# A change to a kernel

A Trainium2 kernel in raw Bass. Each change is traced through the code before it is run; then its result is given, and at the end why.

## The inputs

The reference program's inputs, by name, type and shape:

~~~text
x: float32 [8, 512, 256]
cond_256: float32 [8, 64]
cond_64: float32 [8, 64]
mask_SxS_bk1: bool [512, 512]
L0_cond_Wq: float32 [256, 256]
L0_cond_Wk: float32 [256, 256]
L0_cond_Wv: float32 [256, 256]
L0_cond_Wo: float32 [256, 256]
L0_cond_rms_scale: float32 [256]
L0_cond_Wc: float32 [512, 64]
L0_cond_bc: float32 [512]
L1_cond_rms_w: float32 [256]
L1_cond_wg_W: float32 [256, 8]
L1_cond_wg_b: float32 [8]
L1_cond_gg_W: float32 [64, 8]
L1_cond_gg_b: float32 [8]
L1_cond_W1: float32 [8, 256, 512]
L1_cond_b1: float32 [8, 512]
L1_cond_W2: float32 [8, 512, 512]
L1_cond_b2: float32 [8, 512]
L1_cond_W3: float32 [8, 512, 256]
L1_cond_b3: float32 [8, 256]
L2_cond_input_basis: float32 [64, 256]
L2_cond_mode_to_rank: float32 [64, 64]
L2_cond_output_basis: float32 [64, 256]
L3_cond_q_right: float32 [4, 64]
L3_cond_spectral_gate: float32 [1, 1, 1, 64]
~~~

## The kernel

This version passes the check below. Parts that the changes do not touch are left out, as marked.

~~~python
import numpy as np
from contextlib import ExitStack
import concourse.bass as bass
import concourse.mybir as mybir
F32 = mybir.dt.float32
F32R = mybir.dt.float32r
BF16 = mybir.dt.bfloat16
U8 = mybir.dt.uint8
I32 = mybir.dt.int32
U32 = mybir.dt.uint32
ALU = mybir.AluOpType
ACT = mybir.ActivationFunctionType
AX = mybir.AxisListType
P = 128
B, S, E = 8, 512, 256
H = 16
D = E // H
C = 64
NX = 8
M = 512
KT = E // P
ST = S // P
NT = B * ST
GH = 4
NG = H // GH
GROUPS = B * NG
PARTS = 3
PAIRS = [(0, 0), (1, 0), (0, 1), (1, 1), (0, 2), (2, 0)]
KQ = len(PAIRS) * D
STACK_STEPS = 3
MASKED = -7.0 * 2.0 ** 125
SHIFTS = 2
FLOOR = -1.0e38
TW = 256
TT = TW // P
TOPK = 2
NTILES = B * S * TOPK // TW + NX - 1
REGION = B * S + TW
NULL_ROW = NX * REGION
LOST_ROW = NULL_ROW + TW
RW = E + 2
KB = 64
BETA = 3
HT = M // P
CW = 512
NS, NL = 5, 4
QD = E // 4
W_COLS = ((0, KT * M), (KT * M, (KT + HT) * M), ((KT + HT) * M, (KT + HT) * M + HT * E))
W_ALL = W_COLS[2][1]
B_ALL = 2 * HT + E
CHUNKS = NX * W_ALL // CW
CHUNK_BUFFERS = 3
WARM = 12
KNOWN = B - 2
EARLY = (KNOWN * S * TOPK - NX * (TW - 1)) // TW
LATE = NTILES - EARLY
assert EARLY % 2 == 0
HALVES = EARLY // 2, (LATE + 1) // 2
TABLE_PARTS = 4
class Signal:
    def __init__(self, sem, events, step=1):
        self.sem, self.value, n = sem, {}, 0
        for event in events:
            n += step
            self.value[event] = n
    def at(self, event):
        return self.sem, self.value[event]
class Count:
    def __init__(self, sem, stages):
        self.sem, self.value, self.n, total = sem, {}, 0, 0
        for stage, steps in stages:
            total += steps
            self.value[stage] = total
    def at(self, stage, before=0):
        return self.sem, self.value[stage] - before
class Queue:
    def __init__(self, engine):
        self.engine, self.seen = engine, {}
    def wait_ge(self, sem, value):
        if value > self.seen.get(sem.name, 0):
            self.seen[sem.name] = value
            self.engine.wait_ge(sem, value)
# ... lines 83 to 88 left out
    for _ in range(6):
# ... lines 90 to 94 left out
    for _ in range(6):
# ... lines 96 to 103 left out
    for _ in range(4):
# ... lines 105 to 123 left out
    for _ in range(4):
# ... lines 125 to 184 left out
def attention_order(out):
    def project_steps(b):
        return [("project", b, qk, half) for qk in range(2) for half in range(2)]
    def value_steps(b):
        steps = [("project_v", b, st) for st in range(ST)]
        for n in reversed(range(STACK_STEPS)):
            steps.insert(n + 1, ("stack", b, n))
        return steps
    def finish_steps(b):
        return [("project_o", b, st) for st in range(ST)] + [("chain", b)]
    chains, todo, rests, parted = [], [], [], []
    def work_off():
        step = todo.pop(0)
        if step[0] == "chain":
            chains.append(chain(step[1], out))
        else:
            out.append(step)
            if step[0] == "project":
                rests.append(("rest",) + step[1:])
        if todo and todo[0][0] == "stack":
            work_off()
    for half in range(2):
        for qk in range(2):
            step = ("project", 0, qk, half)
            out.extend((step, ("rest",) + step[1:], ("part",) + step[1:]))
        for qk, part in ((0, 0), (0, 1), (1, 0), (0, 2), (1, 1), (1, 2)):
# ... lines 211 to 216 left out
    for i in range(GROUPS + 3):
# ... lines 218 to 224 left out
        for k in range(ST):
# ... lines 226 to 228 left out
            for n in range(GH):
# ... lines 230 to 253 left out
                if (i < GROUPS or i < GROUPS + 2 and n % 2) and chains and next(chains[0], chains) is chains:
                    chains.pop(0)
            if k == 1 and 0 <= i - 1 < GROUPS:
                out.append(("maxima_rows", i - 1))
            n, step = divmod((i - 1) * ST + k, 2)
            for name, c in ((("store_chunk", n - 2), ("split_chunk", n - 1), ("fetch_chunk", n)), ())[step]:
                if 0 <= c < CHUNKS:
                    out.append((name, c))
            if k == 3 and i == GROUPS - NG // 2:
                out.append(("first_weights",))
            for _ in range(2 if len(todo) > 12 else 1):
                if todo:
                    work_off()
    out.extend(todo)
    return chains
def expert_order(out, side, later):
    def fetch(layer, j):
        if j < NTILES:
            out.append(("fetch_weights", layer, j))
    def fetch_rows(j):
        if j < NTILES:
            out.append(("fetch_rows", j))
    def add_output(j, tt):
        if j >= 0:
            out.append(("add", j, tt))
    def small_step(matrix):
        if next(later, out) is out and matrix:
            next(side, out)
    out.append(("experts",))
    fetch_rows(0)
    for j in range(2):
        for layer in range(3):
            fetch(layer, j)
        fetch_rows(j + 1)
    for j in range(3, NS):
        fetch_rows(j)
    out.append(("quaternions",))
    out.append(("turn", 0))
    for m in range(HT):
        out.append(("layer1", 0, m))
        small_step(False)
    fetch(0, 2)
    out.append(("turn", 1))
    for j in range(NTILES):
        for m in range(HT):
            out.append(("layer2", j, m))
            small_step(m % 2)
        fetch(1, j + 2)
        add_output(j - 1, TT - 1)
        for m in range(HT):
            if j + 1 < NTILES:
                out.append(("layer1", j + 1, m))
            small_step(m % 2 == 0)
        fetch(0, j + 3)
        for tt in range(TT):
            out.append(("layer3", j, tt))
            small_step(tt == 0)
        fetch(2, j + 2)
        if j:
# ... lines 313 to 320 left out
        for step in ("ranked", "mixed", "combined"):
            out.extend(((step, b), (step, b + 1)))
def final_order(out):
# ... lines 324 to 327 left out
    for b in range(B):
# ... lines 329 to 334 left out
        out.append(("store", b))
def stages(order, name):
    return [tuple(at) for step, *at in order if step == name]
def build(nc, d, out):
    with ExitStack() as ctx:
        _build(nc, ctx, d, out)
def _build(nc, ctx, d, out):
    V, A, G, T = nc.vector, nc.scalar, nc.gpsimd, nc.tensor
    first, second, third = [], [], []
    side = []
    pieces = matrices(side)
    class Writer:
        def __init__(self):
            self.order = first
        def append(self, step):
            self.order.append(step)
        def extend(self, steps):
            self.order.extend(steps)
    writer = Writer()
    def piece_by_piece():
        for _ in pieces:
            writer.extend(side)
            side.clear()
            yield
        writer.extend(side)
        side.clear()
    def later(chains):
        for rest in chains:
            yield from rest
        for st in range(ST):
            writer.append(("project_o", B - 1, st))
            yield
        yield from chain(B - 1, writer)
    chains = attention_order(writer)
    writer.order = second
    expert_order(writer, piece_by_piece(), later(chains))
    final_order(third)
    order = first + second + third
    phase = ExitStack()
    def sb(name, shape, dt=F32):
        return phase.enter_context(nc.sbuf_tensor(name, shape, dt))
    def lasting(name, shape, dt=F32):
        return ctx.enter_context(nc.sbuf_tensor(name, shape, dt))
    bank = [ctx.enter_context(nc.psum_tensor(f"bank{i}", [P, 512], F32)) for i in range(8)]
# ... lines 379 to 387 left out
    with nc.sbuf_tensor("stacks0", [P, 2, H, S], BF16) as stacks0:
        pass
    w0 = lasting("w0", [P, W_ALL // CW, 2, CW], F32R)
    with ExitStack() as before:
        x2T = [before.enter_context(nc.sbuf_tensor(f"x2T{i}", [P, KT, S], F32)) for i in range(2)]
        fin = [before.enter_context(nc.sbuf_tensor(f"fin{i}", [P, ST, E], F32)) for i in range(2)]
        x2b = [before.enter_context(nc.sbuf_tensor(f"x2b{i}", [P, ST, E], F32)) for i in range(NL)]
# ... lines 395 to 417 left out
    ranks = lasting("ranks", [P, 2 * ST, NX])
    run = [lasting(f"run{i}", [P, ST + 1, NX]) for i in range(2)]
    idx = [lasting(f"idx{i}", [P, TOPK, ST], U32) for i in range(2)]
    tb = lasting("tb", [P, 8, NX])
    tbi = lasting("tbi", [P, NX], I32)
    ends = lasting("ends", [P, NX], I32)
    tj = lasting("tj", [P, 2, LATE, NX])
    tv = lasting("tv", [P, 5, LATE])
    loaded = lasting("loaded", [P, NTILES + 2])
    identb = sb("identb", [P, P], BF16)
    wqk = sb("wqk", [P, 2, KT, E])
    wv = sb("wv", [P, KT, E])
    mneg = sb("mneg", [P, 2, ST, S], BF16)
    xT = [sb(f"xT{i}", [P, KT, S]) for i in range(2)]
    parts = [sb(f"parts{i}", [P, 2, PARTS, S], BF16) for i in range(2)]
    rest = [sb(f"rest{i}", [P, S]) for i in range(2)]
    qst = [stacks0[:, 0], sb("qst1", [P, H, S], BF16)]
    kst = [stacks0[:, 1], sb("kst1", [P, H, S], BF16)]
    vaug = [sb(f"vaug{i}", [P, ST, H, D + 1]) for i in range(2)]
    junk = [sb(f"junk{i}", [P, S], BF16) for i in range(2)]
    rowmax = [sb(f"rowmax{i}", [P, GH, ST]) for i in range(2)]
    m2 = [sb(f"m2_{i}", [P, ST, P], BF16) for i in range(2)]
    mrow = [sb(f"mrow{i}", [GH * SHIFTS, S], BF16) for i in range(2)]
    pt = [sb(f"pt{i}", [P, S]) for i in range(12)]
    turned = [sb(f"turned{i}", [P, 16, 32]) for i in range(2)]
    rden = [sb(f"rden{i}", [P, 16]) for i in range(2)]
    oT = [sb("oT0", [P, NG // 2, S]), oT_last]
    mask8 = osb[:, :, :].rearrange("p s e -> p (s e)").bitcast(U8).rearrange("p (a s t) -> p a s t", a=2, s=ST)
    condS = sb("condS", [C + 1, B])
    condw = sb("condw", [C, 3, B])
    before_rows = [a[:, :, :].rearrange("p s c -> p (s c)") for a in xw]
    wc, rmsb, modulations = before_rows[0][0:C + 1, 0:2 * E], before_rows[1][0:B, 0:E], before_rows[1][0:B, E:3 * E]
    w_parts = [sb(f"w_parts{i}", [P, 2, CW], F32R) for i in range(CHUNK_BUFFERS)]
    phase.close()
    w = [w0, sb("w1", [P, W_ALL // CW, 2, CW], F32R)]
    biases = [sb(f"biases{i}", [P, B_ALL]) for i in range(NS)]
    rows = [sb(f"rows{i}", [P, TT, RW]) for i in range(NS)]
    full = [sb(f"full{i}", [P, TW]) for i in range(4)]
    rowsT = [[sb(f"rowsT{i}_{n}", [P, KT, TW], F32R) for n in range(2)] for i in range(2)]
    hid1 = [[sb(f"hid1_{i}_{n}", [P, HT, TW], F32R) for n in range(2)] for i in range(2)]
    hid2 = [[sb(f"hid2_{i}_{n}", [P, HT, TW], F32R) for n in range(2)] for i in range(2)]
    yout = [sb(f"yout{i}", [P, TT, E]) for i in range(2)]
    quat = sb("quat", [P, KT, E])
    obm = sb("obm", [KB, E])
    basis = sb("basis", [P, E])
    ab = [sb(f"ab{i}", [P, KT, E]) for i in range(B)]
    rcob = [sb(f"rcob{i}", [P, 2, E]) for i in range(2)]
    ctx.enter_context(phase)
    scratch = [a[:, :, :].rearrange("p k e -> p (k e)") for a in ab]
    w_flat = [a[:, :, :, :].rearrange("p c n x -> p (c n x)") for a in w]
    x2T_hi, x2T_lo = ([a[:, n * KT * S:(n + 1) * KT * S].rearrange("p (k s) -> p k s", k=KT) for a in w_flat] for n in range(2))
    ab_hi, ab_lo = ([a[:, 2 * KT * S + n * KT * E:2 * KT * S + (n + 1) * KT * E] for a in w_flat] for n in range(2))
    x_dram, xT_dram = d["x"], d["xT"]
    split_dram = nc.dram_tensor("split_parts", (B, 2, PARTS, H // 8 * P, S), BF16, kind="Internal").ap()
    modulation_dram = nc.dram_tensor("modulations", (B, 2 * E), F32, kind="Internal").ap()
    x2_dram = nc.dram_tensor("x2", (B * S + TW, E), F32, kind="Internal").ap()
    split_weights = nc.dram_tensor("split_weights", (NX, P, W_ALL // CW, 2, CW), U32, kind="Internal").ap()
    routed = nc.dram_tensor("routed", (LOST_ROW + P, RW), F32, kind="Internal").ap()
    def sem(name):
        return ctx.enter_context(nc.semaphore(name))
    def signal(name, events, step=1):
        return Signal(sem(name), events, step)
    def of(name):
        return stages(order, name)
    projects, rows_at, cols_at = of("project"), of("row"), of("col")
    b_st = [(b, st) for b in range(B) for st in range(ST)]
    projected = signal("projected", projects)
    v_projected = signal("v_projected", of("project_v"))
# ... lines 486 to 504 left out
    exped = signal("exped", cols_at)
# ... lines 506 to 520 left out
    max_found = signal("max_found", rows_at)
# ... lines 522 to 525 left out
    PICKS = {"gate_max": 1, "gate_norm": 2, "pick": 2, "picked": 2, "index": 1}
# ... lines 527 to 529 left out
    TABLE = 3 + 7 + 1, 3, 4, 6
    tables = Count(sem("tables"), [(s, TABLE[s[2]] + ((0, 0, 0, 5), (2, 0, 0, 0))[s[1]][s[2]]) for s in order if s[0] == "table"])
    MATRIX = {"gram": 2, "eliminate": 3, "norm": 3, "unit": 1,
              "gate_quat": 1, "right": 4, "left": 2, "spread": 4, "basis_copy": 1, "basis_quat": 5, "basis_done": 1,
              "ranked": 1, "combined": 1}
    ROOT = (1,) + (4,) * BETA
    ORTHOGONAL = (2,) + ROOT[1:] + (3, 2)
    def matrix_steps(s):
        if s[0] in ("orthogonalise", "root"):
            return ORTHOGONAL[s[1]] if s[0] == "orthogonalise" else ROOT[s[2]]
        return MATRIX[s[0]] - (s[0] == "left" and s[2] == 0)
# ... lines 541 to 548 left out
    padded = sem("padded")
    constants_made = sem("constants_made")
    lows = signal("lows", projects)
    max_split = Count(sem("max_split"), [(at, SHIFTS) for at in of("split_maxima")])
    rows_second = signal("rows_second", of("normalised"))
    CHOICE = {"logits": 2, "gate_max": 1, "gate_norm": 1, "pick": 3, "picked": 2, "count": 1, "ranks": 7, "slot": 1, "index": 3}
# ... lines 555 to 557 left out
    ROOTED = {"shift_rows": 1, "residual": 2 + 4 * BETA, "normalised": 1, "root_x1": 2 + 4 * BETA}
# ... lines 559 to 582 left out
    CONSTANTS = 23
    CHANGED = 2 * NTILES
    N_ENDS = NX
    N_SMALL, N_COND, N_WO, N_QUAT = 10, 4, 2 * GH, 5
    PREPARED = 1 + KT + 3
    misc_stages = ("project", "project_v", "modulation", "maxima_rows", "project_o", "turn_x1", "gate", "place", "gram",
                   "eliminate", "turn", "mixed", "combined", "turn_x2")
    misc_users = [s for s in order if s[0] in misc_stages]
    misc_place = {s: n for n, s in enumerate(misc_users)}
    col_place = {at: n for n, at in enumerate(cols_at)}
    row_place = {at: n for n, at in enumerate(rows_at)}
    project_place = {at: n for n, at in enumerate(projects)}
    hidden_users = [s for s in second + third if s[0] in ("layer1", "layer2", "last")]
    hidden_place = {s: n for n, s in enumerate(hidden_users)}
    outs_place = {at: n for n, at in enumerate(of("layer3"))}
    def evicted(step):
        name, *at = step
        at = tuple(at)
        if name in ("gram", "eliminate", "combined"):
            return matrix.at(step, 1 if name == "gram" else 0)
        return {"project": rests, "project_v": v_ready, "modulation": gains, "maxima_rows": max_rows, "project_o": o_ready,
                "turn_x1": x1T_ready, "gate": logits_ready, "place": ranks_ready, "mixed": mixed_ready, "turn": rows_split,
                "turn_x2": x2T_whole, "last": summed}[name].at(at)
    def misc_bank(step):
        n = misc_place[step]
        return bank[6 + n % 2], n >= 2 and evicted(misc_users[n - 2])
    def hidden_bank(step):
        n = hidden_place[step]
        if n < 4:
            return bank[n], False
        name, *at = hidden_users[n - 4]
        freed = summed.at(tuple(at)) if name == "last" else rectified.at((int(name[-1]), *at))
        return bank[n % 4], freed
    LAST_GROUP = GROUPS - 1
    def chunk_stored(c):
        return dma_split[c % CHUNK_BUFFERS], 16 * (c // CHUNK_BUFFERS + 1)
    def layer_loaded(layer, j):
        return dma_layer[layer][j % 2], 16 * (j // 2 + 1 + (j % 2 == 0))
    def biases_loaded(j):
        return dma_biases[j % NS], 16 * (j // NS + 1)
    def weights_of(j, layer, a, b):
        chunk, first = divmod(W_COLS[layer][0] + a, CW)
        return [w[j % 2][:, chunk, n, first:first + b - a] for n in range(2)]
    def last_product(layer, j):
        return multiplied[layer].at((j, (HT, HT, TT)[layer] - 1))
    def stacks_loaded(queue, b, half):
        if b == 0:
            queue.wait_ge(dma_first[half], 2 * 16 * len(PAIRS))
        else:
            for qk in range(2):
                queue.wait_ge(dma_stack[qk], 16 * len(PAIRS) * b)
    def last_col(b):
        return col_scored.at((b * NG + NG - 1, ST - 1, GH - 1))
    def weighed_all(gi):
        return weighed.at((gi, ST - 1))
# ... lines 638 to 640 left out
    def wide(a):
        return a.unsqueeze(2).to_broadcast([P, ST, NX])
    oh, eq = (gt[:, 4], gt[:, 5]), gt[:, 3]
    def serial(queue, count):
        def step(op, *args, **kw):
            if count.n:
                queue.wait_ge(count.sem, count.n)
            op(*args, **kw).then_inc(count.sem, 1)
            count.n += 1
        return step
    def first_guess(step, O, y, v):
        step(O.tensor_scalar, y.bitcast(I32), v.bitcast(I32), -0.5, float(0x5f3759df), ALU.mult, ALU.add)
    def better_guess(step, O, y, v, tmp):
        step(O.tensor_tensor, tmp, y, y, ALU.mult)
        step(O.tensor_tensor, tmp, tmp, v, ALU.mult)
        step(O.tensor_scalar, tmp, tmp, -0.5, 1.5, ALU.mult, ALU.add)
        step(O.tensor_tensor, y, y, tmp, ALU.mult)
    def inverse_rms(step, O, sums):
        step(O.tensor_scalar, sums[:, 1], sums[:, 0], 1.0 / E, 1e-6, ALU.mult, ALU.add)
        first_guess(step, O, sums[:, 3], sums[:, 1])
        for _ in range(BETA):
            better_guess(step, O, sums[:, 3], sums[:, 1], sums[:, 2])
    def attention_over(queue):
        queue.wait_ge(*max_found.at((LAST_GROUP, GH - 1, ST - 1)))
        queue.wait_ge(*weighed_all(LAST_GROUP))
        queue.wait_ge(*normal.at((LAST_GROUP,)))
        for c in range(CHUNKS - CHUNK_BUFFERS, CHUNKS):
            queue.wait_ge(*chunk_stored(c))
    def sync_program(engine):
        sp = Queue(engine)
        start = nc.sync.dma_start
        def load_x(b):
            if b >= 2:
                sp.wait_ge(*v_projected.at((b - 2, ST - 1)))
            start(xT[b % 2][:, :, :], xT_dram[:, b * S:(b + 1) * S].rearrange("(k p) s -> p k s", p=P)).then_inc(dma_x[b % 2], 16)
        def load_gain(b):
            if b >= 2:
                sp.wait_ge(*rooted.at(("normalised", b - 2)))
            sp.wait_ge(dma_modulations, 16)
            start(gain_shift[b % 2][:, :], modulation_dram[b:b + 1].to_broadcast([P, 2 * E])).then_inc(dma_gain[b % 2], 16)
        def load_xin(b):
            if b >= 2:
                sp.wait_ge(*rooted.at(("normalised", b - 2)))
                sp.wait_ge(*rows_second.at((b - 2,)))
            start(xin[b % 2][:, :, :], x_dram[b * S:(b + 1) * S, :].rearrange("(j p) e -> p j e", p=P)).then_inc(dma_xin[b % 2], 16)
        start(wqk[:, 0], d["WqT"].rearrange("(k p) e -> p k e", p=P)).then_inc(dma_w[0], 16)
        load_x(0)
        start(wqk[:, 1], d["WkT"].rearrange("(k p) e -> p k e", p=P)).then_inc(dma_w[1], 16)
        start(wv[:, :, :], d["WvT"].rearrange("(k p) e -> p k e", p=P)).then_inc(dma_wv, 16)
        start(mask8[:, 0], d["mask"].rearrange("(j p) t -> p j t", p=P)).then_inc(dma_masks, 16)
        start(mask8[:, 1], d["maskT"].rearrange("(j p) t -> p j t", p=P)).then_inc(dma_masks, 16)
        load_x(1)
        for name, *at in order:
            if name == "send":
                qk, half, part = at
                sp.wait_ge(*(high, middle, lows)[part].at((0, qk, half)))
                for r, pair in enumerate(PAIRS):
                    if pair[qk] == part:
                        start((qst, kst)[qk][0][r:KQ:len(PAIRS), half * (H // 2):(half + 1) * (H // 2), :],
                              parts[qk][:, half, part, :]).then_inc(dma_first[half], 16)
            elif name == "part" and at[0]:
                b, qk, half = at
                sp.wait_ge(*lows.at((b, qk, half)))
                start(split_dram[b, qk][:, half * P:(half + 1) * P, :].rearrange("n p s -> p n s"),
                      parts[qk][:, half]).then_inc(dma_parts[qk], 16)
# ... lines 706 to 735 left out
            elif name == "prepare":
                sp.wait_ge(constants_made, CONSTANTS)
                start(routed[NULL_ROW:NULL_ROW + TW, :].rearrange("(t p) c -> p t c", p=P), empty[:, :, :]).then_inc(dma_pad, 16)
                start(x2_dram[B * S:, :].rearrange("(t p) c -> p t c", p=P), empty[:, :, 0:E]).then_inc(dma_pad, 16)
            elif name == "maxima_rows":
# ... lines 741 to 746 left out
            elif name == "pads":
                sp.wait_ge(*gate_pool.at(("ranks", B - 1)))
                for x in range(NX):
                    row = nc.sync.value_load(ends[0:1, x:x + 1], min_val=0, max_val=NULL_ROW - TW)
                    start(routed[bass.ds(row, TW), :].rearrange("(t p) c -> p t c", p=P), empty[:, :, :]).then_inc(dma_ends, 16)
            elif name == "fetch_chunk":
                c, = at
# ... lines 754 to 763 left out
            elif name == "first_weights":
# ... lines 765 to 767 left out
                for layer, (a, z) in enumerate(W_COLS):
                    start(w[0][:, a // CW:z // CW].bitcast(U32), split_weights[0, :, a // CW:z // CW]).then_inc(dma_layer[layer][0], 16)
            elif name == "modulation":
                sp.wait_ge(*gains.at(()))
# ... lines 772 to 777 left out
                if at[0] == 0:
                    load_xin(1)
            elif name == "normalised":
                b, = at
                sp.wait_ge(*rooted.at(("normalised", b)))
                start(x2_dram[b * S:(b + 1) * S, :].rearrange("(j p) e -> p j e", p=P), xw[0][:, :, 0:E]).then_inc(dma_x1, 16)
                if b + 2 < B:
                    load_xin(b + 2)
                    load_gain(b + 2)
            elif name == "experts":
                attention_over(sp)
                sp.wait_ge(dma_pad, 32)
            elif name == "fetch_weights":
                layer, j = at
                sp.wait_ge(*tables.at(("table", int(j >= EARLY), TABLE_PARTS - 1)))
                if j >= 2:
                    sp.wait_ge(*last_product(layer, j - 2))
                elif j == 0:
                    sp.wait_ge(dma_layer[layer][0], 16)
                a, z = W_COLS[layer]
                expert = nc.sync.value_load(table[0:1, NTILES + j:NTILES + j + 1], min_val=0, max_val=NX - 1)
                other = nc.sync.value_load(table[0:1, CHANGED + j:CHANGED + j + 1], min_val=0, max_val=1)
                start(w[j % 2][:, a // CW:z // CW].rearrange("p c n x -> p (c n x)").bitcast(U32),
                      split_weights[bass.ds(expert, 1), :, a // CW:z // CW].rearrange("e p c n x -> p (e c n x)"),
                      cond=other).then_inc(dma_layer[layer][j % 2], 16)
            elif name == "fetch_rows":
                j, = at
# ... lines 805 to 810 left out
                if j >= NS:
                    sp.wait_ge(dma_add, 16 * TT * (j - NS + 1))
                row = nc.sync.value_load(table[0:1, j:j + 1], min_val=0, max_val=NULL_ROW)
                start(rows[n][:, :, :], routed[bass.ds(row, TW), :].rearrange("(t p) c -> p t c", p=P)).then_inc(dma_rows[n], 16)
                expert = nc.sync.value_load(table[0:1, NTILES + j:NTILES + j + 1], min_val=0, max_val=NX - 1)
                start(biases[n][:, :], d["biases"][bass.ds(expert, 1)].rearrange("e p c -> p (e c)")).then_inc(dma_biases[n], 16)
            elif name == "quaternions":
                start(scratch[0], d["cond"].rearrange("b c -> (b c)").unsqueeze(0).to_broadcast([P, B * C])).then_inc(dma_quat, 16)
                start(scratch[1][:, 0:E], d["q_right"].rearrange("b c -> (b c)").unsqueeze(0).to_broadcast([P, E])).then_inc(dma_quat, 16)
                start(scratch[1][:, E:E + QD], d["gate"].unsqueeze(0).to_broadcast([P, QD])).then_inc(dma_quat, 16)
                start(basis[0:KB, :], d["input_basis"]).then_inc(dma_quat, 16)
                start(obm[:, :], d["output_basis"]).then_inc(dma_quat, 16)
            elif name == "fetch_x2":
                b, = at
                sp.wait_ge(dma_add, 16 * TT * NTILES)
                sp.wait_ge(*matrix.at(("basis_done",)))
                if b >= NL:
# ... lines 828 to 835 left out
    def tensor_program(engine):
        pe = Queue(engine)
        def take(bank_and_signal):
            ps, freed = bank_and_signal
            if freed:
                pe.wait_ge(*freed)
            return ps
        def products(ps, weights, factors):
            for k, (w, x) in enumerate(zip(weights, factors)):
                for n, (p, q) in enumerate(((0, 0), (0, 1), (1, 0))):
                    product = T.matmul(ps, w[p], x[q], start=(k == 0 and n == 0), stop=(k == len(weights) - 1 and n == 2))
            return product
        def side_stage(step):
            name, *at = step
            if name == "gram":
                ps = take(misc_bank(step))
                pe.wait_ge(dma_small, 16 * N_SMALL)
                T.matmul(ps[0:KB, 0:KB], raw[:, 0], raw[:, 0], start=True, stop=True).then_inc(side_pe.sem, 1)
            elif name == "eliminate":
                j, = at
# ... lines 856 to 861 left out
            elif name == "mixed":
                b, = at
                ps = take(misc_bank(step))
                pe.wait_ge(*matrix.at(("ranked", b)))
                pe.wait_ge(padded, len(rcob) + 1)
                T.matmul(ps[:, 0:E], mtrT[:, :], rcob[b % 2][:, 0], start=True, stop=True).then_inc(side_pe.sem, 1)
            elif name == "combined":
                b, = at
# ... lines 870 to 876 left out
        for _ in range(WARM):
            T.matmul(bank[0][:, 0:P], ident[:, :], ident[:, :], start=True, stop=True)
        for step in order:
# ... lines 880 to 889 left out
            elif name == "project_v":
# ... lines 891 to 893 left out
                for k in range(KT):
                    product = T.matmul(ps[:, 0:E], xT[b % 2][:, k, st * P:(st + 1) * P], wv[:, k, :],
                                       start=(k == 0), stop=(k == KT - 1))
                product.then_inc(v_projected.sem, 1)
            elif name == "modulation":
                ps = take(misc_bank(step))
# ... lines 900 to 903 left out
            elif name == "row":
# ... lines 905 to 907 left out
                if n >= 3:
                    pe.wait_ge(*max_found.at(rows_at[n - 3]))
                stacks_loaded(pe, b, h // (H // 2))
                T.matmul(bank[n % 3][:, :], qst[b % 2][0:KQ, h, st * P:(st + 1) * P], kst[b % 2][0:KQ, h, :],
                         start=True, stop=True).then_inc(row_scored.sem, 1)
            elif name == "col":
# ... lines 914 to 917 left out
                if n >= 2:
                    pe.wait_ge(*exped.at(cols_at[n - 2]))
                pe.wait_ge(dma_mrow[gi % 2], 16 * (gi // 2 + 1))
                pe.wait_ge(constants_made, CONSTANTS)
# ... lines 922 to 928 left out
            elif name == "weigh":
# ... lines 930 to 935 left out
                pe.wait_ge(constants_made, CONSTANTS)
                pe.wait_ge(*exped.at((gi, kt - kt % 2 + 1, GH - 1)))
                if kt % 2 == 0:
                    pe.wait_ge(*cleared.at((gi, kt, 0)))
# ... lines 940 to 982 left out
                         start=True, stop=True).then_inc(gated.sem, 1)
            elif name == "place":
                b, = at
                ps = take(misc_bank(step))
                pe.wait_ge(*gate_pool.at(("count", b)))
                pe.wait_ge(constants_made, CONSTANTS)
                flat = cnt[:, :, :].rearrange("p s x -> p (s x)")
                T.matmul(ps[:, 0:ST * NX], upper[:, :], flat, start=True, stop=True)
                T.matmul(ps[:, ST * NX:2 * ST * NX], ones[:, :], flat, start=True, stop=True).then_inc(counted.sem, 1)
            elif name == "experts":
                attention_over(pe)
            elif name == "turn":
                j, = at
                ps = take(misc_bank(step))
                pe.wait_ge(dma_rows[j % NS], 16 * (j // NS + 1))
                for k in range(KT):
                    for tt in range(TT):
                        product = T.transpose(ps[:, k * TW + tt * P:k * TW + (tt + 1) * P],
                                              rows[j % NS][:, tt, k * P:(k + 1) * P], ident[:, :])
                product.then_inc(rows_turned.sem, 1)
            elif name == "layer1":
                j, m = at
                ps = take(hidden_bank(step))
                pe.wait_ge(*layer_loaded(0, j))
                pe.wait_ge(*rows_split.at((j,)))
                products(ps[:, 0:TW], [weights_of(j, 0, k * M + m * P, k * M + (m + 1) * P) for k in range(KT)],
                         [[x[:, k, :] for x in rowsT[j % 2]] for k in range(KT)]).then_inc(multiplied[0].sem, 1)
            elif name == "layer2":
                j, m = at
                ps = take(hidden_bank(step))
                pe.wait_ge(*layer_loaded(1, j))
                pe.wait_ge(*hidden_low.at((1, j, HT - 1)))
                products(ps[:, 0:TW], [weights_of(j, 1, k * M + m * P, k * M + (m + 1) * P) for k in range(HT)],
                         [[x[:, k, :] for x in hid1[j % 2]] for k in range(HT)]).then_inc(multiplied[1].sem, 1)
            elif name == "layer3":
                j, tt = at
# ... lines 1019 to 1022 left out
                pe.wait_ge(*layer_loaded(2, j))
                pe.wait_ge(*hidden_low.at((2, j, HT - 1)))
                products(ps[:, 0:E], [[x[:, k, tt * P:(tt + 1) * P] for x in hid2[j % 2]] for k in range(HT)],
                         [weights_of(j, 2, k * E, (k + 1) * E) for k in range(HT)]).then_inc(multiplied[2].sem, 1)
            elif name == "turn_x2":
                b, k = at
# ... lines 1029 to 1043 left out
    def scalar_program(engine):
        act = Queue(engine)
        for step in order:
            name, *at = step
            if name == "project":
# ... lines 1049 to 1051 left out
                if b == 1:
                    for sent in dma_first:
                        act.wait_ge(sent, 2 * 16 * len(PAIRS))
                elif b:
                    act.wait_ge(dma_parts[qk], 32 * (b - 1))
# ... lines 1057 to 1062 left out
            elif name == "project_v":
                b, st = at
                ps, _ = misc_bank(step)
                act.wait_ge(*v_projected.at((b, st)))
                if b >= 2:
                    act.wait_ge(*weighed_all((b - 2) * NG + NG - 1))
# ... lines 1069 to 1084 left out
            elif name == "col":
# ... lines 1086 to 1088 left out
                if n >= len(pt):
                    act.wait_ge(*weighed.at(cols_at[n - len(pt)][:2]))
                A.activation(pt[n % len(pt)][:, :], bank[3 + n % 2][:, :], ACT.Exp, scale=float(D) ** -0.5).then_inc(exped.sem, 1)
            elif name == "project_o":
                b, st = at
# ... lines 1094 to 1119 left out
                A.activation(gt[:, 1], gt[:, 0], ACT.Exp).then_inc(gate_exped.sem, 1)
            elif name == "ranks":
                b, = at
                ps, _ = misc_bank(("place", b))
                act.wait_ge(*counted.at((b,)))
                if b:
                    act.wait_ge(*gate_pool.at(("ranks", b - 1)))
                A.activation(ranks[:, :, :].rearrange("p s x -> p (s x)"), ps[:, 0:2 * ST * NX],
                             ACT.Copy).then_inc(ranks_ready.sem, 1)
            elif name == "experts":
                attention_over(act)
            elif name == "turn":
                j, = at
                ps, _ = misc_bank(step)
                act.wait_ge(*rows_turned.at((j,)))
                if j >= 2:
                    act.wait_ge(*last_product(0, j - 2))
                A.activation(rowsT[j % 2][0][:, :, :].rearrange("p k t -> p (k t)"), ps[:, :], ACT.Copy).then_inc(rows_high.sem, 1)
            elif name in ("layer1", "layer2"):
                n = int(name[-1])
                j, m = at
# ... lines 1141 to 1149 left out
                if place >= len(full):
                    act.wait_ge(hidden_low.sem, place - len(full) + 1)
                A.activation(full[place % len(full)][:, :], ps[:, 0:TW], ACT.Relu,
                             bias=biases[j % NS][:, column:column + 1]).then_inc(rectified.sem, 1)
            elif name == "layer3":
                j, tt = at
                act.wait_ge(*y_biased.at((j, tt)))
                A.activation(yout[j % 2][:, tt], yout[j % 2][:, tt], ACT.Copy,
                             scale=rows[j % NS][:, tt, E:E + 1]).then_inc(y_scaled.sem, 1)
            elif name == "mixed":
                b, = at
                ps, _ = misc_bank(step)
                act.wait_ge(*side_pe.at(step))
                if b >= 2:
                    act.wait_ge(*side_pe.at(("combined", b - 2)))
                A.activation(rcob[b % 2][0:KB, 1], ps[0:KB, 0:E], ACT.Copy, scale=cond_cols[:, 0, b:b + 1]).then_inc(mixed_ready.sem, 1)
            elif name == "turn_x2":
                b, k = at
# ... lines 1168 to 1180 left out
    def vector_program(engine):
# ... lines 1182 to 1185 left out
        def gate_step(op, *args, **kw):
            op(*args, **kw).then_inc(gate_dve.sem, 1)
            gate_n[0] += 1
        def square(sums, src, n):
            if n >= 2:
                dve.wait_ge(squares.sem, n - 1)
            V.tensor_tensor_reduce(squared[n % 2][:, :], src, src, 1.0, 0.0, ALU.mult, ALU.add, sums).then_inc(squares.sem, 1)
        def side_stage(step):
# ... lines 1194 to 1249 left out
            elif name == "right":
                i, = at
                R = (((0, 1), (1, 1), (2, 1), (3, 1)), ((1, -1), (0, 1), (3, -1), (2, 1)),
# ... lines 1253 to 1256 left out
            elif name == "left":
                i, k = at
                L = (((0, 1), (1, -1), (2, -1), (3, -1)), ((1, 1), (0, 1), (3, -1), (2, 1)),
# ... lines 1260 to 1292 left out
        def over_tiles(a, n):
            return a.unsqueeze(1).to_broadcast([P, n, NX])
        def over_experts(a, n):
            return a.unsqueeze(2).to_broadcast([P, n, NX])
        for step in order:
            name, *at = step
            if name == "rest":
# ... lines 1300 to 1304 left out
                if n >= 2:
                    dve.wait_ge(*lows.at(projects[n - 2]))
                V.tensor_tensor(rest[n % 2][:, :], ps[:, :], parts[qk][:, half, 0, :], ALU.subtract).then_inc(rests.sem, 1)
            elif name == "masks":
                dve.wait_ge(ident_made, 2)
                V.tensor_copy(identb[:, :], ident[:, :]).then_inc(masks_made, 1)
                V.memset(bank[5][:, :], 0.0).then_inc(masks_made, 1)
                dve.wait_ge(dma_masks, 32)
                V.tensor_scalar(mneg[:, 0], mask8[:, 0], MASKED, None, ALU.mult).then_inc(masks_made, 1)
                V.tensor_scalar(mneg[:, 1], mask8[:, 1], MASKED, None, ALU.mult).then_inc(masks_made, 1)
            elif name == "prepare":
                dve.wait_ge(constants_made, CONSTANTS)
# ... lines 1317 to 1330 left out
            elif name == "row":
# ... lines 1332 to 1335 left out
                if n >= 2:
                    dve.wait_ge(max_found.sem, n - 1)
                if gi >= 2:
                    dve.wait_ge(*max_split.at((gi - 2,)))
                V.tensor_tensor_reduce(junk[n % 2][:, :], bank[n % 3][:, :], mneg[:, 0, st, :], 1.0, FLOOR, ALU.add, ALU.max,
                                       rowmax[gi % 2][:, hh, st:st + 1]).then_inc(max_found.sem, 1)
            elif name == "clear":
                gi, kt, hh = at
                pr = pt[col_place[gi, kt, hh] % len(pt)]
                dve.wait_ge(*exped.at((gi, kt, hh)))
                dve.wait_ge(masks_made, 4)
                V.scalar_tensor_tensor(pr[:, :], mneg[:, 1, kt, :], -MASKED, pr[:, :], ALU.add, ALU.min).then_inc(cleared.sem, 1)
            elif name == "normalise":
                gi, = at
# ... lines 1350 to 1415 left out
            elif name == "table":
# ... lines 1417 to 1450 left out
                elif part == 3:
                    if not late:
# ... lines 1453 to 1455 left out
                        v(V.tensor_scalar, taken, taken, 0.0, None, ALU.max)
                        v(V.tensor_tensor, taken, taken, tb[:, 0], ALU.min)
                    v(V.tensor_scalar, used, expert, float(NX), float(TW), ALU.is_lt, ALU.mult)
                    v(V.tensor_tensor, chunk, chunk, used, ALU.mult)
                    v(V.scalar_tensor_tensor, table[:, start:start + n], expert, float(REGION), chunk, ALU.mult, ALU.add)
                    v(V.tensor_scalar, table[:, NTILES + start:NTILES + start + n], expert, float(NX - 1), None, ALU.min)
                    v(V.tensor_scalar, loaded[:, slots], expert, float(NX - 1), None, ALU.min)
                    v(V.tensor_tensor, table[:, CHANGED + start:CHANGED + start + n], loaded[:, slots],
                      loaded[:, start:start + n], ALU.not_equal)
            elif name == "experts":
                attention_over(dve)
            elif name == "turn":
                j, = at
                ps, _ = misc_bank(step)
                hi, lo = (rowsT[j % 2][n][:, :, :].rearrange("p k t -> p (k t)") for n in range(2))
                dve.wait_ge(*rows_high.at((j,)))
                V.tensor_tensor(lo, ps[:, :], hi.bitcast(F32), ALU.subtract).then_inc(rows_split.sem, 1)
            elif name in ("layer1", "layer2"):
                n = int(name[-1])
                j, m = at
                hi, lo = (part[:, m, :] for part in (hid1, hid2)[n - 1][j % 2])
                h = full[(rectified.value[n, j, m] - 1) % len(full)]
                if j >= 2:
# ... lines 1479 to 1481 left out
            elif name == "layer3":
                j, tt = at
                dve.wait_ge(*multiplied[2].at((j, tt)))
                if j >= 2:
                    dve.wait_ge(dma_add, 16 * TT * (j - 1))
                V.tensor_tensor(yout[j % 2][:, tt], bank[4 + outs_place[j, tt] % 2][:, 0:E], biases[j % NS][:, 2 * HT:],
                                ALU.add).then_inc(y_biased.sem, 1)
# ... lines 1489 to 1507 left out
    def gpsimd_program(engine):
# ... lines 1509 to 1513 left out
        def constant(op, *args, **kw):
            if made[0]:
                pool.wait_ge(constants_made, made[0])
            op(*args, **kw).then_inc(constants_made, 1)
            made[0] += 1
        G.memset(ident[:, :], 0.0).then_inc(ident_made, 1)
        pool.wait_ge(ident_made, 1)
        G.affine_select(out=ident[:, :], in_=ident[:, :], compare_op=ALU.not_equal, fill=1.0, base=0, pattern=[[-1, P]],
                        channel_multiplier=1).then_inc(ident_made, 1)
# ... lines 1523 to 1526 left out
        for step in order:
            name, *at = step
            if name == "part":
# ... lines 1530 to 1532 left out
                G.tensor_tensor(parts[qk][:, half, 2, :], rest[n % 2][:, :], parts[qk][:, half, 1, :],
                                ALU.subtract).then_inc(lows.sem, 1)
            elif name == "split_maxima":
                gi, = at
                found = rowmax[gi % 2][:, :, :]
                first_part, second_part = (m2[gi % 2][:, :, k * GH:(k + 1) * GH].rearrange("p s h -> p h s") for k in range(SHIFTS))
                pool.wait_ge(constants_made, CONSTANTS)
                pool.wait_ge(*max_found.at((gi, GH - 1, ST - 1)))
                if gi >= 2:
                    pool.wait_ge(*max_turned.at((gi - 2,)))
# ... lines 1543 to 1545 left out
            elif name == "constants":
                pool.wait_ge(*lows.at((0, 1, 1)))
                constant(G.memset, kst[1][KQ:KQ + SHIFTS, :, :], -1.0)
                for i in range(2):
# ... lines 1550 to 1662 left out
                    for n in range(TOPK):
                        pool.wait_ge(dma_scatter[n], 16 * ST * (b - 1))
                choice(G.tensor_copy, idx[b % 2][:, k], gs[:, 7])
            elif name == "scatter":
                b, k, st = at
                pool.wait_ge(*gate_pool.at(("index", b, TOPK - 1)))
                pool.wait_ge(*(rows_second.at((b,)) if k else rooted.at(("normalised", b))))
                G.indirect_dma_start(routed, bass.IndirectOffsetOnAxis(ap=idx[b % 2][:, k, st:st + 1], axis=0),
                                     xw[k][:, st, :], None).then_inc(dma_scatter[k], 16)
            elif name == "experts":
                attention_over(pool)
                G.memset(basis[KB:P, :], 0.0).then_inc(padded, 1)
                for n, a in enumerate(rcob):
                    pool.wait_ge(padded, n + 1)
                    G.memset(a[KB:P, :, :], 0.0).then_inc(padded, 1)
                pool.wait_ge(padded, len(rcob) + 1)
            elif name == "add":
                j, tt = at
                pool.wait_ge(*y_scaled.at((j, tt)))
                pool.wait_ge(dma_x1, 16 * (B if j >= EARLY else KNOWN))
                if j:
                    pool.wait_ge(dma_add, 16 * TT * j)
                G.indirect_dma_start(x2_dram, bass.IndirectOffsetOnAxis(ap=rows[j % NS][:, tt, E + 1:E + 2].bitcast(U32), axis=0),
                                     yout[j % 2][:, tt], None, compute_op=ALU.add).then_inc(dma_add, 16)
    block = ctx.enter_context(nc.Block())
    block.sync(sync_program)
# ... lines 1689 to 1692 left out
def kernel(**inputs):
# ... lines 1694 to 1699 left out
    def columns(b):
        return b.reshape(NX, M // P, P).transpose(0, 2, 1)
    def by_halves(m):
        return m.reshape(E, 2, H // 2, D).transpose(0, 1, 3, 2).reshape(E, E)
    def rows_of(m):
        return m.reshape(NX, m.shape[1] // P, P, m.shape[2]).transpose(0, 2, 1, 3).reshape(NX, P, -1)
# ... lines 1706 to 1720 left out
    d = {n[3:]: nc.dram_tensor(n, v.shape, mybir.dt.from_np(v.dtype), kind="ExternalInput").ap()
         for n, v in arrays.items()}
    out = nc.dram_tensor("out", (B * S, E), F32, kind="ExternalOutput").ap()
# ... lines 1724 to 1727 left out
~~~

## The check

Each version is built for the chip and then run in the instruction-level simulator with its race detector on. The run must end, and the outputs must be finite and agree with the reference within bounds. A version can fail by a data race, a semaphore race, a deadlock, NaN or inf, wrong values, a read of memory that it has not written, or a refusal by the build. The simulator fills memory that was never written with NaN and refuses most reads of bytes that still belong to an earlier tile.

## Change 1, to the kernel above

~~~diff
--- before.py
+++ after.py
@@ -261,6 +261,15 @@
                     out.append((name, c))
             if k == 3 and i == GROUPS - NG // 2:
                 out.append(("first_weights",))
+            if (i, k) == (GROUPS, 1):
+                out.extend((("near",), ("fetch_rows", 0)))
+                for layer in range(3):
+                    out.append(("fetch_weights", layer, 0))
+            if (i, k) == (GROUPS + 1, 2):
+                out.append(("turn", 0))
+            if (i, k) == (GROUPS + 2, 0):
+                for m in range(HT):
+                    out.append(("layer1", 0, m))
             for _ in range(2 if len(todo) > 12 else 1):
                 if todo:
                     work_off()
@@ -279,25 +288,20 @@
     def small_step(matrix):
         if next(later, out) is out and matrix:
             next(side, out)
-    out.append(("experts",))
-    fetch_rows(0)
-    for j in range(2):
-        for layer in range(3):
-            fetch(layer, j)
-        fetch_rows(j + 1)
-    for j in range(3, NS):
+    out.append(("experts", "transfers"))
+    fetch_rows(1)
+    for layer in range(3):
+        fetch(layer, 1)
+    for j in range(2, NS):
         fetch_rows(j)
     out.append(("quaternions",))
-    out.append(("turn", 0))
-    for m in range(HT):
-        out.append(("layer1", 0, m))
-        small_step(False)
     fetch(0, 2)
-    out.append(("turn", 1))
     for j in range(NTILES):
         for m in range(HT):
             out.append(("layer2", j, m))
             small_step(m % 2)
+            if (j, m) == (0, 1):
+                out.extend((("experts", "engines"), ("turn", 1)))
         fetch(1, j + 2)
         add_output(j - 1, TT - 1)
         for m in range(HT):
@@ -424,13 +428,13 @@
     tj = lasting("tj", [P, 2, LATE, NX])
     tv = lasting("tv", [P, 5, LATE])
     loaded = lasting("loaded", [P, NTILES + 2])
-    identb = sb("identb", [P, P], BF16)
     wqk = sb("wqk", [P, 2, KT, E])
     wv = sb("wv", [P, KT, E])
-    mneg = sb("mneg", [P, 2, ST, S], BF16)
     xT = [sb(f"xT{i}", [P, KT, S]) for i in range(2)]
     parts = [sb(f"parts{i}", [P, 2, PARTS, S], BF16) for i in range(2)]
     rest = [sb(f"rest{i}", [P, S]) for i in range(2)]
+    identb = sb("identb", [P, P], BF16)
+    mneg = sb("mneg", [P, 2, ST, S], BF16)
     qst = [stacks0[:, 0], sb("qst1", [P, H, S], BF16)]
     kst = [stacks0[:, 1], sb("kst1", [P, H, S], BF16)]
     vaug = [sb(f"vaug{i}", [P, ST, H, D + 1]) for i in range(2)]
@@ -449,14 +453,16 @@
     wc, rmsb, modulations = before_rows[0][0:C + 1, 0:2 * E], before_rows[1][0:B, 0:E], before_rows[1][0:B, E:3 * E]
     w_parts = [sb(f"w_parts{i}", [P, 2, CW], F32R) for i in range(CHUNK_BUFFERS)]
     phase.close()
+    def tile_buffers(i):
+        return ([sb(f"rowsT{i}_{n}", [P, KT, TW], F32R) for n in range(2)], [sb(f"hid1_{i}_{n}", [P, HT, TW], F32R) for n in range(2)],
+                [sb(f"hid2_{i}_{n}", [P, HT, TW], F32R) for n in range(2)], sb(f"yout{i}", [P, TT, E]))
+    biases, rows = [sb("biases0", [P, B_ALL])], [sb("rows0", [P, TT, RW])]
+    full = [sb(f"full{i}", [P, TW]) for i in range(4)]
+    first_tile_buffers = tile_buffers(0)
     w = [w0, sb("w1", [P, W_ALL // CW, 2, CW], F32R)]
-    biases = [sb(f"biases{i}", [P, B_ALL]) for i in range(NS)]
-    rows = [sb(f"rows{i}", [P, TT, RW]) for i in range(NS)]
-    full = [sb(f"full{i}", [P, TW]) for i in range(4)]
-    rowsT = [[sb(f"rowsT{i}_{n}", [P, KT, TW], F32R) for n in range(2)] for i in range(2)]
-    hid1 = [[sb(f"hid1_{i}_{n}", [P, HT, TW], F32R) for n in range(2)] for i in range(2)]
-    hid2 = [[sb(f"hid2_{i}_{n}", [P, HT, TW], F32R) for n in range(2)] for i in range(2)]
-    yout = [sb(f"yout{i}", [P, TT, E]) for i in range(2)]
+    rowsT, hid1, hid2, yout = zip(first_tile_buffers, tile_buffers(1))
+    biases += [sb(f"biases{i}", [P, B_ALL]) for i in range(1, NS)]
+    rows += [sb(f"rows{i}", [P, TT, RW]) for i in range(1, NS)]
     quat = sb("quat", [P, KT, E])
     obm = sb("obm", [KB, E])
     basis = sb("basis", [P, E])
@@ -592,7 +598,7 @@
     col_place = {at: n for n, at in enumerate(cols_at)}
     row_place = {at: n for n, at in enumerate(rows_at)}
     project_place = {at: n for n, at in enumerate(projects)}
-    hidden_users = [s for s in second + third if s[0] in ("layer1", "layer2", "last")]
+    hidden_users = [s for s in order if s[0] in ("layer1", "layer2", "last")]
     hidden_place = {s: n for n, s in enumerate(hidden_users)}
     outs_place = {at: n for n, at in enumerate(of("layer3"))}
     def evicted(step):
@@ -660,6 +666,11 @@
         first_guess(step, O, sums[:, 3], sums[:, 1])
         for _ in range(BETA):
             better_guess(step, O, sums[:, 3], sums[:, 1], sums[:, 2])
+    def projections_over(queue):
+        queue.wait_ge(*v_projected.at((B - 1, ST - 1)))
+        queue.wait_ge(*lows.at(projects[-1]))
+        for qk in range(2):
+            queue.wait_ge(dma_parts[qk], 32 * (B - 1))
     def attention_over(queue):
         queue.wait_ge(*max_found.at((LAST_GROUP, GH - 1, ST - 1)))
         queue.wait_ge(*weighed_all(LAST_GROUP))
@@ -690,7 +701,8 @@
         start(mask8[:, 0], d["mask"].rearrange("(j p) t -> p j t", p=P)).then_inc(dma_masks, 16)
         start(mask8[:, 1], d["maskT"].rearrange("(j p) t -> p j t", p=P)).then_inc(dma_masks, 16)
         load_x(1)
-        for name, *at in order:
+        for step in order:
+            name, *at = step
             if name == "send":
                 qk, half, part = at
                 sp.wait_ge(*(high, middle, lows)[part].at((0, qk, half)))
@@ -784,7 +796,9 @@
                 if b + 2 < B:
                     load_xin(b + 2)
                     load_gain(b + 2)
-            elif name == "experts":
+            elif name == "near":
+                projections_over(sp)
+            elif step == ("experts", "transfers"):
                 attention_over(sp)
                 sp.wait_ge(dma_pad, 32)
             elif name == "fetch_weights":
@@ -989,7 +1003,7 @@
                 flat = cnt[:, :, :].rearrange("p s x -> p (s x)")
                 T.matmul(ps[:, 0:ST * NX], upper[:, :], flat, start=True, stop=True)
                 T.matmul(ps[:, ST * NX:2 * ST * NX], ones[:, :], flat, start=True, stop=True).then_inc(counted.sem, 1)
-            elif name == "experts":
+            elif step == ("experts", "engines"):
                 attention_over(pe)
             elif name == "turn":
                 j, = at
@@ -1003,6 +1017,9 @@
             elif name == "layer1":
                 j, m = at
                 ps = take(hidden_bank(step))
+                if j == 0:
+                    pe.wait_ge(*max_found.at(rows_at[-1]))
+                    pe.wait_ge(*exped.at(cols_at[-1]))
                 pe.wait_ge(*layer_loaded(0, j))
                 pe.wait_ge(*rows_split.at((j,)))
                 products(ps[:, 0:TW], [weights_of(j, 0, k * M + m * P, k * M + (m + 1) * P) for k in range(KT)],
@@ -1126,7 +1143,9 @@
                     act.wait_ge(*gate_pool.at(("ranks", b - 1)))
                 A.activation(ranks[:, :, :].rearrange("p s x -> p (s x)"), ps[:, 0:2 * ST * NX],
                              ACT.Copy).then_inc(ranks_ready.sem, 1)
-            elif name == "experts":
+            elif name == "near":
+                projections_over(act)
+            elif step == ("experts", "engines"):
                 attention_over(act)
             elif name == "turn":
                 j, = at
@@ -1462,8 +1481,13 @@
                     v(V.tensor_scalar, loaded[:, slots], expert, float(NX - 1), None, ALU.min)
                     v(V.tensor_tensor, table[:, CHANGED + start:CHANGED + start + n], loaded[:, slots],
                       loaded[:, start:start + n], ALU.not_equal)
-            elif name == "experts":
+            elif name == "near":
+                projections_over(dve)
+            elif step == ("experts", "engines"):
                 attention_over(dve)
+                V.memset(basis[KB:P, :], 0.0).then_inc(padded, 1)
+                for a in rcob:
+                    V.memset(a[KB:P, :, :], 0.0).then_inc(padded, 1)
             elif name == "turn":
                 j, = at
                 ps, _ = misc_bank(step)
@@ -1669,13 +1693,8 @@
                 pool.wait_ge(*(rows_second.at((b,)) if k else rooted.at(("normalised", b))))
                 G.indirect_dma_start(routed, bass.IndirectOffsetOnAxis(ap=idx[b % 2][:, k, st:st + 1], axis=0),
                                      xw[k][:, st, :], None).then_inc(dma_scatter[k], 16)
-            elif name == "experts":
+            elif step == ("experts", "engines"):
                 attention_over(pool)
-                G.memset(basis[KB:P, :], 0.0).then_inc(padded, 1)
-                for n, a in enumerate(rcob):
-                    pool.wait_ge(padded, n + 1)
-                    G.memset(a[KB:P, :, :], 0.0).then_inc(padded, 1)
-                pool.wait_ge(padded, len(rcob) + 1)
             elif name == "add":
                 j, tt = at
                 pool.wait_ge(*y_scaled.at((j, tt)))
~~~

### Trace

1. The hunks, in the diff's order.
 - `attention_order`: at (32,1) adds `near`, `fetch_rows 0` and three `fetch_weights` for tile 0. At (33,2) adds `turn 0`. At (34,0) adds four `layer1 0` steps (GROUPS = 32, HT = 4).
 - `expert_order`: `experts` splits into `transfers` and `engines`. Four `small_step(False)` calls go, and `turn 1` follows layer2 (0,1).
 - First-phase SBUF: `identb` and `mneg` move behind `rest`.
 - Second-phase SBUF: `biases0`, `rows0`, `full` and the tile-0 buffers come first, then `w1`.
 - `hidden_users` comes from `order`.
 - `projections_over` is new, called on SP, ACT and DVE.
 - The PE's layer1 gets two waits when j is 0.
 - The `basis` and `rcob` memsets move from GpSimd to VectorE.

2. Does the early tile stay inside memory that `projections_over` frees?
 - Old buffers, bytes per partition: wqk 4096, wv 2048, xT 2×4096, parts 2×6144, rest 2×2048. Sum 30720.
 - New buffers: biases0 1056, rows0 2064, full 4×1024, rowsT0 2×2048, hid1_0 2×4096, hid2_0 2×4096, yout0 2048. Sum 29744.
 - The new set ends 976 bytes short of the old set's end, so small alignment padding also fits. `w1` starts in the tail of `rest`, but its first DMA follows `transfers`. `identb` and `mneg` lie above 30720 and are overlaid only by later buffers.

3. Does `projections_over` cover every user of those 30720 bytes?
 - wqk and xT are read by the projections; the last `lows` follows rest, which follows the product.
 - wv and xT are read by `project_v`; `v_projected.at((7, 3))` covers the last.
 - `rest` is read by GpSimd in the op that increments `lows`.
 - `parts` is read by DMAs. Batches 1 to 7 each add 2×16 per qk, so 224 in all, and the wait is `32 * (B - 1)` = 224. A full total leaves no partial completion.
 - Batch 0's sends were awaited by ACT at `b == 1` through `dma_first`.
 The DMA into rows0 and biases0 is behind SP's wait, rowsT0 and `full` behind ACT's, and the rowsT0 lows and hid1_0 behind VectorE's. GpSimd writes none of them. Covered.

4. Could the early steps wait on something later in the order? All engines walk one order, so only forward waits are dangerous.
 - `maxima_rows 31` is appended at (32,1) before `near`, so SP sends it first.
 - The last row belongs to i = 31. Column placement is left out. The `i < GROUPS + 2` condition and the three extra rounds fit columns at i-2, ending at i = 33, before layer1 at (34,0).
 - `fetch_weights` waits on `table 0`, part 3. Its place in `chain` is left out. It needs batches 0 to 5; batch 5's last group is 23, and its chain has several rounds before i = 32.
 No printed line shows a forward wait.

5. PSUM for the early tile.
 - Layer1 (0,0..3) takes hidden places 0..3, hence banks 0..3 with no `freed` signal.
 - Banks 0..2 held row scores, and the new `max_found.at(rows_at[-1])` closes them. Bank 3 held column scores `bank[3 + n % 2]`, and `exped.at(cols_at[-1])` closes it.
 - Layer2 (0,0) has place 4 and waits for layer1 (0,0)'s `rectified`. Because `hidden_users` now reads `order`, the early layer1 steps have places.
 - `turn 0` takes bank 6 or 7 through `misc_bank`; its eviction signal is `rows_split`, and its successor two places later waits for that. Layer3 uses banks 4 and 5 after `engines`.
 No bank is shared without a wait.

6. Tile 0's weights are the delicate DRAM read. `attention_over` used to guarantee all 64 chunks stored before this fetch.
 - At (32,1), (i-1)*4+k = 125, so stores have been issued only up to chunk 60. Chunk 63 is issued at (33,2). Expert 7 owns chunks 56..63.
 - Does tile 0 read expert 7? The table runs in expert order with slot 0 first. Six batches make 6144 picks, a mean of 768 per expert, so expert 0 has a full 256-row tile unless routing is very uneven.
 - Expert 0's chunks are 0..7, already loaded by `first_weights`; the wait on `dma_layer[layer][0]` at 16 follows that, and `cond=other` should be false.
 - A detector taking the whole dynamic range would also have objected to early row fetches beside `pads` and the last batches' scatters. The resolved address is disjoint. This remains dependent on the data.

7. `dma_pad` 32 now comes after `fetch_rows 0`. Does tile 0 touch padding? EARLY = (6144-2040)//256 = 16, so at least sixteen tiles are full and tile 0 reads real rows. Its additions go to real tokens, not the rows from `B * S`. Tile 1 onward is fetched after `transfers`. Lines 805-810, with the scatter waits, are left out.

8. Work before `engines` on the compute engines.
 - Layer2 (0,0) and (0,1) write only `full`, hid2_0 and PSUM, and read hid1_0 and w0. All are in the freed region or w0, which was loaded by the first weights after batch 6's stacks.
 - The `small_step` at m = 1 can reach a matrix piece only once `later` is exhausted; `later` still holds batch 7's projections and chain, whose printed buffers are lasting ones such as `oT_last`.
 - `turn 1` writes rowsT1 after `attention_over`.

9. Moved memsets: VectorE may write SBUF partitions 64..127. Their addresses alias attention buffers, and `attention_over(dve)` comes directly before. `padded` still gets 1 + 2 = 3 increments, and the PE waits for `len(rcob) + 1` = 3. The three writes are disjoint, and no later one reads an earlier one, so the dropped waits between them ordered nothing needed. The basis DMA writes only rows 0..63. Waits in the left-out parts of `side_stage` cannot be checked.

10. The python: `zip` yields pairs, so `rowsT[j % 2][n]` and `yout[j % 2]` index as before. The new SP loop keeps `name, *at`. Layer loads for j = 0 still total 32, matching `16 * (j // 2 + 1 + 1)`. Four fewer `later` steps shift its tail; about ten slots per tile remain before tile 16's table is needed near j = 12, so the shift is small.

11. Weighing: no certain fault was found. The riskiest new access is tile 0's `split_weights` read before all chunks are stored, held safe by expert 0 being first and by the `dma_layer[layer][0]` wait. The riskiest reuse of SBUF is closed by `projections_over`, and of PSUM by the two layer1 waits. The remaining doubt is the left-out place of table 0 and of the columns, where a forward wait would deadlock. The forecast is a pass.

Verdict before the run: it passes the check (chance of passing: 77 in 100).

### Result

The version passed the check. It also gave the right result on a Trainium2 chip.

## Why change 1 passed

A near version failed with a data race:

~~~text
RaceCondition: Serialization hazard (Pool instruction with Q7 core 4 writing SBUF partitions 64-79 then Pool instruction with Q7 core 0 writing SBUF partitions 64-79): the earlier instruction is Pool instruction #673 and engine Pool is only synchronized with Pool instructions through #671 when the current instruction issues; two Q7 cores both reading, or both writing, the same 16 SBUF partitions at the same time can corrupt data and hang the Pool engine (seen on trn2 hardware). Make the Pool engine wait for the earlier instruction's completion before it issues the current one.
Earlier instruction:
[cut]
~~~

From that version to this one:

~~~diff
--- before.py
+++ after.py
@@ -1486,4 +1486,7 @@
             elif step == ("experts", "engines"):
                 attention_over(dve)
+                V.memset(basis[KB:P, :], 0.0).then_inc(padded, 1)
+                for a in rcob:
+                    V.memset(a[KB:P, :, :], 0.0).then_inc(padded, 1)
             elif name == "turn":
                 j, = at
@@ -1693,9 +1696,4 @@
             elif step == ("experts", "engines"):
                 attention_over(pool)
-                G.memset(basis[KB:P, :], 0.0).then_inc(padded, 1)
-                for n, a in enumerate(rcob):
-                    pool.wait_ge(padded, n + 1)
-                    G.memset(a[KB:P, :, :], 0.0).then_inc(padded, 1)
-                pool.wait_ge(padded, len(rcob) + 1)
             elif name == "add":
                 j, tt = at
~~~

The easiest place to break was the padding of `basis` and `rcob`. The settled rule is that a Pool compute instruction counts its Q7 cores from the operand's start partition. `G.memset(basis[KB:P, :], 0.0)` starts at 64, so core 0 writes partitions 64-79. A Pool operand starting at 0 gives those partitions to core 4.

The message reports exactly this pair of cores, with Pool synchronized only through #671 while #673 is the earlier instruction. The later instruction is likely the `basis` memset. The earlier one is likely work on all 128 partitions from the deferred steps of the last batches, since two `small_step` calls now precede `("experts", "engines")`. Its name is cut.

`attention_over(pool)` waits on other engines and chunk DMAs, not on Pool's own last instruction. The old waits on `padded` stand only after the first memset. In the starting kernel `experts` preceded every `small_step`, which likely kept that work behind the memsets; the Pool lines are left out.

The passing version writes the same bytes with `V.memset(basis[KB:P, :], 0.0)` after `attention_over(dve)`, so no Q7 core is involved. `padded` still reaches 3, the PE's `len(rcob) + 1`.

Early tile 0 is held by `projections_over`, by the `max_found` and `exped` waits, and by the 29744 bytes fitting into 30720.

The trace in hindsight. The forecast was right. Steps 2, 3 and 5 carried it, closing the early reuse of SBUF and PSUM. Their sums recount: 30720 and 29744 bytes, 976 spare, 224 for `dma_parts`, EARLY 16, 64 chunks.

Step 9 checked the moved memsets for engine legality, aliasing and the count of 3. It never asked what they had risked on Pool, so the core mapping was missed.

Steps 4, 6, 7, 8 and 10 rested partly on left-out lines or a guess: column placement, the place of table 0, the slot order of experts, the row-fetch waits, batch 7's tail and when tile 16's table is needed. The pass settles the deadlock doubt of step 4, and the early weight read of step 6 for the tested data only.

To carry over. When a Pool compute instruction starting at a nonzero partition gets new Pool neighbours, map both to Q7 cores from their start partitions and look for a wait on the earlier one's own completion; waits on other engines' signals need not supply it.
